# A change to a kernel

A Trainium2 kernel in raw Bass. Each change is traced through the code before it is run; then its result is given, and at the end why.

## The inputs

From the reference program:

~~~python
kernel_name = 'mk_gnn_resnorm_d2_gnn_r8_f70c3b'
~~~

The reference program's inputs, by name, type and shape:

~~~text
x: float32 [1250, 512]
src: int32 [21250]
dst: int32 [21250]
node_vec1: float32 [1250, 1]
L0_gnn_W1: float32 [512, 1024]
L0_gnn_b1: float32 [1024]
L0_gnn_W2: float32 [1024, 512]
L0_gnn_b2: float32 [512]
L0_gnn_eps: float32 [1]
L1_gnn_f_w1: float32 [64, 16]
L1_gnn_f_b1: float32 [16]
L1_gnn_f_w2: float32 [16, 16]
L1_gnn_f_b2: float32 [16]
L1_gnn_s1_w: float32 [4, 16, 512]
L1_gnn_s1_b: float32 [4, 512]
L1_gnn_b1_w: float32 [4, 16, 512]
L1_gnn_b1_b: float32 [4, 512]
L1_gnn_wq: float32 [4, 512, 512]
L1_gnn_bq: float32 [4, 512]
L1_gnn_wk: float32 [4, 512, 512]
L1_gnn_bk: float32 [4, 512]
L1_gnn_wv: float32 [4, 512, 512]
L1_gnn_bv: float32 [4, 512]
L1_gnn_wo: float32 [4, 512, 512]
L1_gnn_bo: float32 [4, 512]
L1_gnn_s2_w: float32 [4, 16, 512]
L1_gnn_s2_b: float32 [4, 512]
L1_gnn_b2_w: float32 [4, 16, 512]
L1_gnn_b2_b: float32 [4, 512]
L1_gnn_m_w1: float32 [4, 512, 512]
L1_gnn_m_b1: float32 [4, 512]
L1_gnn_m_w2: float32 [4, 512, 512]
L1_gnn_m_b2: float32 [4, 512]
~~~

## The kernel

This version passes the check below. Parts that the changes do not touch are left out, as marked.

~~~python
from contextlib import ExitStack
import numpy as np
import concourse.bass as bass
from concourse import mybir
ALU = mybir.AluOpType
ACT = mybir.ActivationFunctionType
AX = mybir.AxisListType
F32 = mybir.dt.float32
F32R = mybir.dt.float32r
BF16 = mybir.dt.bfloat16
F16 = mybir.dt.float16
I32 = mybir.dt.int32
P = 128
N = 1250
D = 512
E = 21250
H1 = 1024
L = 4
H = 4
KD = D // P
NT = -(-N // P)
NP = NT * P
ET = 125
NE = E // ET
HOT = 4
NEP = 2 * NE + 4
NOTHING = -1e30
LOWEST = -1e29
EPS = 1e-5
BANK = 512
ROUND = 12582912.0
TWO_PI = (6.28125, 0.0019353071693331003, 1.0253131677018246e-11)
GROUPS = [(0, 512), (512, 512), (1024, N - 1024)]
TILES_OF = [range(0, 4), range(4, 8), range(8, NT)]
NG = NT // 2
UNITS = [(g, h, s) for g in range(NG) for h in range(H) for s in range(2)]
def rows(t):
    return min(P, N - t * P)
ON_SCALAR = ("XT", "H", "M1", "T", "K")
ON_VECTOR = ("NB", "C1", "C2", "Y", "WO", "FS", "FB", "T", "M2", "Q", "K", "V")
STEPS = ("W", "OS", "QP", "N0", "SIN", "EXP", "AV", "S0")
MASK_PLACE = (0, 1, 2, 3, 4, 0, 2, 3, 4, 0)
def after(jobs, job, step):
    n = jobs.index(job) + 1
    return jobs[:n] + [step] + jobs[n:]
def l0_jobs():
    jobs = [("XT", t, 0) for t in range(NT)]
    jobs += [("NB", m, g) for g in range(3) for m in range(KD)]
    jobs += [("H", m, g) for g in range(3) for m in range(H1 // P)]
    for job, step in ((("H", 0, 2), "C2"), (("H", 1, 1), "C1")):
        for g in (2, 1, 0):
            jobs = after(jobs, job, (step, g, 0))
    jobs = after(jobs, ("H", 7, 0), ("SIN", 0, 0))
    jobs = after(jobs, ("H", 3, 1), ("EXP", 0, 0))
    return jobs
def turned_and_dense(product, dense, weights, norm0=False):
    jobs, late = [], int(norm0)
# ... lines 58 to 72 left out
def wo_m1_jobs():
    jobs = after(turned_and_dense("WO", "M1", "M1"), ("WO", 0, 0), ("AV", 0, 0))
    jobs = [("OS", t, 0) for t in range(2)] + jobs
    for t in range(2, NT):
        jobs.insert(jobs.index(("WO", t - 2, 0)), ("OS", t, 0))
    return after(jobs, ("M1", 1, 1), ("W", "M2", 0))
def qkv_jobs(product, norm0=False):
    jobs = turned_and_dense(product, "Q", "Q", norm0)
    jobs = after(jobs, ("Q", 1, 1), ("W", "K", 0))
    jobs += [("K", m, g) for g in range(3) for m in range(KD)]
    jobs = after(jobs, ("K", KD - 1, 1), ("W", "V", 0))
    jobs += [("V", t, 0) for t in range(NT)]
    jobs = after(jobs, ("V", NT - 3, 0), ("S0", 0, 0))
    for gh in range(2):
        jobs = after(jobs, ("V", 2 + gh, 0), ("QP", gh, 0))
    return jobs
def m2_last_jobs():
    return [("M2", t, 0) for t in range(NT)]
class Counts:
    def __init__(self, jobs, before=None):
        self.jobs, self.products, self.before = jobs, [], before
        first = before.next_bank if before else 0
        self.made, self.act_out, self.dve_out, self.bank = {}, {}, {}, {}
        made, act, dve = before.end if before else (0, 0, 0)
        for kind, a, b in jobs:
# ... lines 98 to 110 left out
    def eight_before(self, n):
        if n >= 8:
            return self.products[n - 8], self
        if self.before:
            return self.before.products[n - 8], self.before
        return None, self
class Now:
    def __init__(self, made, act, dve, block):
        self.made, self.act, self.dve, self.block = made, act, dve, block
def gnn_kernel(nc, x_in, src, dst, noise, W1, b1, W2, b2, eps0, f_w1, f_b1, f_w2, f_b2, s1_w, s1_b,
               b1_w, b1_b, wq, bq, wk, bk, wv, bv, wo, bo, s2_w, s2_b, b2_w, b2_b, m_w1, m_b1,
               m_w2, m_b2, out):
    l0 = Counts(l0_jobs())
# ... lines 124 to 130 left out
    U = len(UNITS)
    GH = NG * H
    def now(i, eng=None):
        values = [i * per[n] + start[n] for n in range(3)]
        if eng is not None:
            values = [eng.snap(value) for value in values]
        return Now(*values, i)
    def y_stats(t):
        return max(2 * t - 1, 0)
    def n0_stats(t):
        return min(2 * t + 2, 2 * NT - 1)
    zero_now = Now(0, 0, 0, -1)
    last = now(L - 1)
    W_IN_BLOCK = {"WO": 3, "M1": 4, "M2": 5, "Q": 6, "K": 7, "V": 8}
    def w_index(kind, block):
        return 6 * block + W_IN_BLOCK[kind]
    def w_parts(kind, block):
        return (6 + KD - 1) * block + W_IN_BLOCK[kind] + 1 + (KD - 1) * (W_IN_BLOCK[kind] >= W_IN_BLOCK["WO"])
    def w_place(kind):
        return (W_IN_BLOCK[kind] + 1) % 2
    def w_loads(kind, block):
        c = W_IN_BLOCK[kind]
        return 3 * block + ((c + 1) // 2 if c % 2 else c // 2 + 1)
    x_first = nc.dram_tensor("x_first", (NT * P, D), F32, kind="Internal").ap()
    mask_dram = nc.dram_tensor("mask_dram", (NT, P, NP), F32, kind="Internal").ap()
    with ExitStack() as ctx:
        def sb(name, shape, dt=F32):
            return ctx.enter_context(nc.sbuf_tensor(name, shape, dt))
        def sem(name):
            return ctx.enter_context(nc.semaphore(name))
        ident = sb("ident", [P, P])
# ... lines 162 to 166 left out
        half = sb("half", [P, 1])
        small = sb("small", [P, 2, 4])
        eps1 = sb("eps1", [P, 1])
        table = sb("table", [1, NT], I32)
        col_bias = sb("col_bias", [P, 3, KD])
        l0_bias = sb("l0_bias", [P, H1 // P])
        f_bias = sb("f_bias", [16, 2])
        SLAB = [("x", 20480), ("cond", 5024), ("q", 20480), ("kh", 40960), ("v", 20480), ("yp", 40960), ("q_parts", 4096), ("s_first", 5120),
# ... lines 175 to 178 left out
        for name, size in SLAB:
            offset[name] = base
            base += size
        def at(part, plus, name, shape, dt=F32):
            return nc.alloc_sbuf_tensor_at(name, shape, dt, offset=offset[part] + plus)
        x = at("x", 0, "x", [P, NT, D])
        cond = at("cond", 0, "cond", [96, N], F32R)
        q = at("q", 0, "q", [P, KD, N])
        kh = at("kh", 0, "kh", [P, 2, KD, NP], F32R)
# ... lines 188 to 197 left out
        def s_of(u):
            return s[0:rows(u % 2 + 2 * UNITS[u][0]), u % 2, :] if u else s_first[:]
# ... lines 200 to 203 left out
        relu_out = v[:, 0:2, :]
        counts = at("kh", 0, "counts", [P, NT, NP])
        phase = at("yp", 20480, "phase", [64, 2, N])
        xT = at("yp", 0, "xT", [P, KD, N])
        mask_out = at("yp", 20480, "mask_out", [P, 2, NP])
        mask_log = at("yp", 30720, "mask_log", [P, 2, NP])
        hidden = at("kh", 0, "hidden", [P, H1 // P, N])
        w1_l0 = at("w", 16384, "w1_l0", [P, KD, H1])
        w2_l0 = at("w", 0, "w2_l0", [P, H1 // P, D])
        x1 = at("v", 0, "x1", [P, NT, D])
        iota_n = at("yp", 0, "iota_n", [P, NP], F16)
# ... lines 215 to 219 left out
        tl_iota = at("yp", 20608, "tl_iota", [NT, NE])
        tl_i32 = at("yp", 21504, "tl_i32", [NT, NE], I32)
        parts = at("yp", 24896, "parts", [1, 3, NT])
        spans = at("yp", 24832, "spans", [P, 4])
        bounds = at("yp", 24576, "bounds", [NT, 4])
        edge_of = at("yp", 24640, "edge_of", [NT, 2])
        edge_of_i = at("yp", 24672, "edge_of_i", [NT, 2], I32)
# ... lines 227 to 231 left out
        ps = ctx.enter_context(nc.psum_tensor("ps", [P, 8, BANK], F32))
        ps_flat = ps[:].rearrange("p b c -> p (b c)")
        idx_in, x_in_s, small_in, noise_in = sem("idx_in"), sem("x_loaded"), sem("small_in"), sem("noise_in")
        w1_in, w2_in, b2_in = sem("w1_in"), sem("w2_in"), sem("b2_in")
        consts = sem("consts")
        idx_t, tiles_s = sem("idx_transposed"), sem("edge_tables")
# ... lines 238 to 242 left out
        made = sem("product_made")
        act_out, dve_out = sem("copied_by_scalar"), sem("copied_by_vector")
        stat_s, mv_ready, rstd_ready, ve_s, biased = (
            sem("stats_made"), sem("mean_var_ready"), sem("rstd_ready"), sem("ve"), sem("bias_added"))
        l0_twice, l0_ready = sem("x_twice"), sem("l0_normed")
        mask_ln, mask_dve, mask_ready, mask_saved = sem("mask_ln"), sem("mask_dve"), sem("mask_ready"), [sem(f"mask_saved_{n}") for n in range(2)]
        mask_in = [sem(f"mask_in_{n}") for n in range(5)]
        padded, tails_clear = sem("padding_cleared"), sem("tails_clear")
# ... lines 251 to 261 left out
        x1_saved, x1_in, x1_late, added, y_out, out_s = sem("x1_saved"), sem("x1_in"), sem("x1_late"), sem("x1_added"), sem("y_out"), sem("out_written")
        passed = sem("passed_waits")
        block = ctx.enter_context(nc.Block())
        CONSTS = 11
        QUADS_AT, BEFORE_AT = 2 ** 8, 2 ** 14
        TILES_DONE = 13
        def edge_tiles(eng, j):
            packed = eng.value_load(table[0:1, bass.ds(j, 1)], min_val=0, max_val=2 ** 24 - 1)
            first = eng.snap(packed & (QUADS_AT - 1)).with_bounds(min_val=0, max_val=NE - 1)
            quads = eng.snap((packed >> 8) & (BEFORE_AT // QUADS_AT - 1)).with_bounds(min_val=1, max_val=NE // HOT + 1)
            before = eng.snap(packed >> 14).with_bounds(min_val=0, max_val=NT * (NE // HOT + 1))
            return first, quads, before
        @block.sync
        def _(sp):
            for a, ind in enumerate((src, dst)):
                r = ind.rearrange("(t e) -> t e", e=ET)
                sp.dma_start(idx_rows[:, 2 * a, :], r[0:P]).then_inc(idx_in, 16)
                sp.dma_start(idx_rows[0:NE - P, 2 * a + 1, :], r[P:NE]).then_inc(idx_in, 16)
            sp.dma_start(f_mats[0:64, 0:16], f_w1[:, :]).then_inc(small_in, 16)
            sp.dma_start(f_mats[0:16, 16:32], f_w2[:, :]).then_inc(small_in, 16)
            sp.dma_start(f_bias[:, 0:1], f_b1.rearrange("(p o) -> p o", o=1)).then_inc(small_in, 16)
            sp.dma_start(f_bias[:, 1:2], f_b2.rearrange("(p o) -> p o", o=1)).then_inc(small_in, 16)
            sp.dma_start(eps1[:], eps0.rearrange("(o n) -> o n", o=1).broadcast_to([P, 1])).then_inc(small_in, 16)
            sp.dma_start(l0_bias[:], b1.rearrange("(m p) -> p m", p=P), allow_slow_non_contiguous=True).then_inc(small_in, 16)
            sp.dma_start(x[:, 0:NT - 1, :], x_in[0:(NT - 1) * P].rearrange("(t p) d -> p t d", p=P)).then_inc(x_in_s, 16)
            sp.dma_start(x[0:rows(NT - 1), NT - 1, :], x_in[(NT - 1) * P:N]).then_inc(x_in_s, 16)
            sp.dma_start(w1_l0[:], W1.rearrange("(k p) n -> p k n", p=P)).then_inc(w1_in, 16)
            sp.dma_start(w2_l0[:], W2.rearrange("(k p) n -> p k n", p=P)).then_inc(w2_in, 16)
            sp.dma_start(row_bias[:, 2, :], b2.rearrange("(o n) -> o n", o=1).broadcast_to([P, D])).then_inc(b2_in, 16)
            def load_col(n, b, i, s_):
                sp.dma_start(col_bias[:, n, :], b[i].rearrange("(m p) -> p m", p=P),
                             allow_slow_non_contiguous=True).then_inc(s_, 16)
            def load_row(n, b, i, s_):
                sp.dma_start(row_bias[:, n, :], b[bass.ds(i, 1)].broadcast_to([P, D])).then_inc(s_, 16)
            def load_film(i, sw, sb_, bw, bb):
                for c, (wt, bt) in enumerate(((sw, sb_), (bw, bb))):
                    for r in range(3):
                        sp.dma_start(film_raw[32 * r:32 * r + 16, c * D:(c + 1) * D], wt[i]).then_inc(film_in, 16)
                        sp.dma_start(film_raw[32 * r + 16:32 * r + 17, c * D:(c + 1) * D], bt[bass.ds(i, 1)]).then_inc(film_in, 16)
            def load_w(kind, wt, i):
                p = w_place(kind)
                sp.dma_start(w_raw[:, p, 1, :, :], wt[i].rearrange("(k p) n -> p k n", p=P)).then_inc(w_in[p], 16)
# ... lines 304 to 313 left out
            sp.dma_start(phase[0:32, 0, :], noise.rearrange("n o -> o n").broadcast_to([32, N])).then_inc(noise_in, 16)
            sp.wait_ge(padded, 2)
            load_film(0, s1_w, s1_b, b1_w, b1_b)
            sp.wait_ge(made, l0.end[0])
            load_w("Q", wq, 0)
            sp.wait_ge(l0_twice, 2 * NT)
            load_row(2, m_b2, 0, mb2_in)
# ... lines 321 to 324 left out
            def load_mask(t):
                sp.dma_start(masks[MASK_PLACE[t]][:], mask_dram[t]).then_inc(mask_in[MASK_PLACE[t]], 16)
            def attention_loads(jl, c, i):
                sp.wait_ge(made, c.made + jl.made["Q", KD - 1, 2])
                load_w("V", wv, i)
                load_mask(0)
                sp.wait_ge(made, c.made + jl.made["K", KD - 1, 2])
                load_w("WO", wo, i)
                load_mask(1)
            attention_loads(qkv0, zero_now, 0)
            def block_loads(c, more):
                i = c.block
                sp.wait_ge(film_ready, 2 * i + 1)
                load_film(i, s2_w, s2_b, b2_w, b2_b)
                sp.wait_ge(made, c.made)
                for t in range(2, NT):
                    if t >= 5:
                        old = max(n for n in range(t) if MASK_PLACE[n] == MASK_PLACE[t])
                        sp.wait_ge(masked, i * U + UNITS.index((old // 2, H - 1, old % 2)) + 1)
                    load_mask(t)
                sp.wait_ge(turned, i * U + U)
# ... lines 346 to 381 left out
        def _(pool):
# ... lines 383 to 385 left out
            nc.gpsimd.memset(edge[:, 1, :], -1.0).then_inc(consts, 1)
            pool.wait_ge(consts, 4)
            nc.gpsimd.affine_select(out=ident[:], in_=ident[:], compare_op=ALU.not_equal, fill=1.0, base=0,
                                    pattern=[[-1, P]], channel_multiplier=1).then_inc(consts, 1)
            nc.gpsimd.iota(iota_n[:], [[1, NP]], base=0, channel_multiplier=0,
                           allow_small_or_imprecise_dtypes=True).then_inc(consts, 1)
            nc.gpsimd.iota(tl_i32[:], [[1, NE]], base=0, channel_multiplier=0).then_inc(consts, 1)
            nc.gpsimd.iota(edge_of_i[:], [[P, 2]], base=0, channel_multiplier=P).then_inc(consts, 1)
            nc.gpsimd.memset(earlier[:], 1.0).then_inc(consts, 1)
            pool.wait_ge(consts, CONSTS - 2)
            nc.gpsimd.affine_select(out=earlier[:], in_=earlier[:], compare_op=ALU.is_gt, fill=0.0, base=0,
                                    pattern=[[1, NT]], channel_multiplier=-1).then_inc(consts, 1)
            nc.gpsimd.iota(rep[0:32, 0:1].bitcast(I32), [[0, 1]], base=1, channel_multiplier=1).then_inc(consts, 1)
            def rstd_of(t, n):
                R = rows(t)
                pool.wait_ge(mv_ready, n + 1)
                pool.sem_inc(passed)
                nc.gpsimd.tensor_scalar(ve[0:R, t:t + 1], mv[0:R, t, 1:2], EPS, None, ALU.add).then_inc(ve_s, 1)
                pool.wait_ge(ve_s, n + 1)
                nc.gpsimd.tensor_tensor(rstd[0:R, t:t + 1], ve[0:R, t:t + 1], half[0:R, :], ALU.pow).then_inc(rstd_ready, 1)
            def split_film(n):
                pool.wait_ge(film_in, (n + 1) * 12 * 16)
                pool.sem_inc(passed)
                nc.gpsimd.tensor_copy(film[:], film_raw[:]).then_inc(film_hi, 1)
                pool.wait_ge(film_hi, n + 1)
                nc.gpsimd.tensor_tensor(film[64:96, :], film_raw[64:96, :], film[64:96, :].bitcast(F32),
                                        ALU.subtract).then_inc(film_ready, 1)
                pool.wait_ge(film_ready, n + 1)
            pool.wait_ge(made, l0.made["NB", KD - 1, 2])
            pool.wait_ge(x_in_s, 32)
            pool.wait_ge(b2_in, 16)
            for t in range(NT):
                xt = x[0:rows(t), t, :]
                nc.gpsimd.tensor_tensor(xt, xt, xt, ALU.add).then_inc(l0_twice, 1)
                pool.wait_ge(l0_twice, 2 * t + 1)
                nc.gpsimd.tensor_tensor(xt, xt, row_bias[0:rows(t), 2, :], ALU.add).then_inc(l0_twice, 1)
            pool.wait_ge(made, l0.made["C2", 2, 0])
            nc.gpsimd.memset(film_raw[:], 0.0).then_inc(padded, 1)
            pool.wait_ge(padded, 1)
            nc.gpsimd.affine_select(out=film_raw[0:32, 0:D], in_=film_raw[0:32, 0:D], compare_op=ALU.not_equal, fill=1.0,
                                    base=-17, pattern=[[0, D]], channel_multiplier=1).then_inc(padded, 1)
# ... lines 427 to 432 left out
            def add_bias(t, jl, c, row):
                R = rows(t)
                pool.wait_ge(dve_out, c.dve + jl.dve_out["FS", t, 0])
                nc.gpsimd.tensor_tensor(x[0:R, t, :], x[0:R, t, :], row_bias[0:R, row, :], ALU.add).then_inc(biased, 1)
            pool.wait_ge(x1_saved, 16 * NT)
            pool.wait_ge(bo_in, 16)
            for t in range(NT):
                add_bias(t, qkv0, zero_now, 1)
            def split_head_outputs(t, i):
                tile = slice(t * P, t * P + rows(t))
                pool.wait_ge(o_high, i * NT + t + 1)
                nc.gpsimd.tensor_tensor(kh[:, 1, :, tile], q[:, :, tile], kh[:, 0, :, tile].bitcast(F32),
                                        ALU.subtract).then_inc(o_ready, 1)
            def pool_block(c, more):
                i = c.block
# ... lines 448 to 459 left out
                if more:
                    pool.wait_ge(made, c.made + wo_m1.made["FB", NT - 1, 0])
                    split_film(2 * i + 2)
                    pool.wait_ge(bo_in, i * 16 + 32)
                    for t in range(NT + 1):
                        if t < NT:
# ... lines 466 to 471 left out
            for t in (*range(2, NT), 0, 1):
                R = rows(t)
                if t == 2:
                    pool.wait_ge(x1_in, 16 * (NT - 2))
                elif t == 0:
                    pool.wait_ge(x1_late, 32)
                pool.wait_ge(biased, 2 * L * NT)
                nc.gpsimd.tensor_tensor(x[0:R, t, :], x[0:R, t, :], x1[0:R, t, :], ALU.add).then_inc(added, 1)
            for t in range(NT):
                rstd_of(t, (2 * L + 1) * NT + t)
        @block.scalar
        def _(act):
            act.wait_ge(tiles_s, TILES_DONE)
            with act.Fori(0, NT // 2) as jj:
                for place in range(2):
                    j = act.snap(jj * 2 + place)
                    _, quads, before = edge_tiles(act, j)
                    act.wait_ge(hot_used, (before + quads) * HOT + HOT)
                    nc.scalar.copy(counts[:, :, bass.ds(j * P, P)],
                                   ps_flat[:, BANK * 3 * place:BANK * 3 * place + NP].rearrange("p (i d) -> p i d", d=P)
                                   ).then_inc(counts_out, 1)
            for t in range(NT):
                R = rows(t)
                act.wait_ge(made, l0.made["XT", t, 0])
                nc.scalar.copy(xT[:, :, t * P:t * P + R],
                               ps[:, l0.bank["XT", t, 0], :].rearrange("p (k r) -> p k r", r=P)[:, :, 0:R]).then_inc(act_out, 1)
            for t in range(NT):
                act.wait_ge(mask_dve, 2 * t + 1)
                nc.scalar.activation(mask_log[:, t % 2, :], mask_log[:, t % 2, :], ACT.Ln).then_inc(mask_ln, 1)
            for kind, a, b in l0.jobs:
# ... lines 502 to 510 left out
                if (a, b) == (0, 0):
                    act.wait_ge(mask_ready, NT)
                act.wait_ge(made, l0.made[kind, a, b])
                c0, cn = GROUPS[b]
                nc.scalar.activation(hidden[:, a, c0:c0 + cn], ps[:, l0.bank[kind, a, b], 0:cn], ACT.Relu,
                                     bias=l0_bias[:, a:a + 1]).then_inc(act_out, 1)
            def q_part(gh, i, queries_out=None):
                g, h = gh // H, gh % H
                wd = rows(2 * g) + rows(2 * g + 1)
                if gh < 2:
                    act.wait_ge(dve_out, queries_out)
                else:
                    act.wait_ge(scored, i * U + 2 * gh - 2)
                nc.scalar.copy(q_parts[:, gh % 2, 0, 0:wd], q[:, h, g * 2 * P:g * 2 * P + wd]).then_inc(q_high, 1)
            def split_head_outputs(t, i):
                R = rows(t)
                act.wait_ge(head_out, i * GH + (t // 2 + 1) * H)
                nc.scalar.copy(kh[:, 0, :, t * P:t * P + R], q[:, :, t * P:t * P + R]).then_inc(o_high, 1)
            def exp(u, i):
                g, h, k = UNITS[u]
                R = rows(2 * g + k)
                act.wait_ge(negm_s, i * U + u + 1)
                nc.scalar.activation(s_of(u), s_of(u), ACT.Exp, bias=small[0:R, u % 2, 1:2],
                                     accum_out=small[0:R, u % 2, 2:3]).then_inc(exp_done, 1)
            def products(jl, c, norm):
                for kind, a, b in jl.jobs:
# ... lines 537 to 548 left out
                    elif kind in ON_SCALAR:
                        act.wait_ge(made, c.made + jl.made[kind, a, b])
                        bank = ps[:, jl.bank[kind, a, b], :]
                        if kind == "T":
                            R = rows(a)
# ... lines 554 to 572 left out
            def attention(c):
                i = c.block
                for u, (g, h, k) in enumerate(UNITS):
# ... lines 576 to 584 left out
                    R = rows(2 * g + k)
# ... lines 586 to 603 left out
        def _(dve):
            step = [0]
            def chain(ins):
                step[0] += 1
                ins.then_inc(dv, 1)
                dve.wait_ge(dv, step[0])
# ... lines 610 to 620 left out
            dve.wait_ge(idx_t, 1)
            nc.vector.tensor_copy(edge[:, 0, 0:NE], ps[0:ET, 0, 0:NE]).then_inc(tiles_s, 1)
            nc.vector.tensor_copy(edge[:, 1, 0:NE], ps[0:ET, 1, 0:NE]).then_inc(tiles_s, 1)
            for a in range(2):
                nc.vector.tensor_copy(tl[:, a, :], ps[0:NT, 2 + a, 0:NE]).then_inc(tiles_s, 1)
            chain(nc.vector.tensor_copy(tl_iota[:], tl_i32[:]))
            chain(nc.vector.tensor_copy(edge_of[:], edge_of_i[:]))
            dve.wait_ge(tiles_s, 12)
            nc.vector.tensor_scalar(rel[:, 0, :], tl[:, 1, :], edge_of[:, 0:1], None, ALU.is_ge)
            chain(nc.vector.tensor_scalar(rel[:, 1, :], tl[:, 0, :], edge_of[:, 1:2], None, ALU.is_lt))
# ... lines 631 to 641 left out
            chain(nc.vector.tensor_scalar(beyond, beyond, 0.25, 0.375, ALU.mult, ALU.add))
            nc.vector.tensor_scalar(beyond, beyond, ROUND, ROUND, ALU.add, ALU.subtract).then_inc(bounds_ready, 1)
            dve.wait_ge(bounds_turned, 1)
            chain(nc.vector.tensor_copy(parts[:], ps[0:1, 4, 0:3 * NT].rearrange("p (a j) -> p a j", j=NT)))
            chain(nc.vector.scalar_tensor_tensor(parts[:, 0, :], parts[:, 1, :], float(QUADS_AT), parts[:, 0, :], ALU.mult, ALU.add))
            nc.vector.scalar_tensor_tensor(table[:], parts[:, 2, :], float(BEFORE_AT), parts[:, 0, :], ALU.mult, ALU.add).then_inc(tiles_s, 1)
            dve.wait_ge(small_in, 16 * 6)
            chain(nc.vector.tensor_scalar(eps1[:], eps1[:], 1.0, None, ALU.add))
            dve.wait_ge(tiles_s, TILES_DONE)
            dve.sem_inc(hot_used, HOT)
            with dve.Fori(0, NT // 2) as jj:
                blocks = [(dve.snap((jj * 2 + n) * P), *edge_tiles(dve, jj * 2 + n)) for n in range(2)]
                for block_start, first, quads, before in blocks:
                    with dve.Fori(0, quads) as k:
                        t = dve.snap(first + k * HOT)
                        n = dve.snap((before + k) * HOT)
                        for m in range(HOT):
# ... lines 659 to 661 left out
                            nc.vector.tensor_scalar(hot[0:ET, m, NP:NP + P], iota_n[0:ET, bass.ds(block_start, P)],
                                                    edge[:, 1, bass.ds(t + m, 1)], None, ALU.is_equal).then_inc(hot_ready, 1)
            def stats_begin(t):
                nc.vector.bn_stats(stat6[0:rows(t), t, :], x[0:rows(t), t, :]).then_inc(stat_s, 1)
            def stats_end(t, n):
                R = rows(t)
                dve.wait_ge(stat_s, n + 1)
                dve.sem_inc(passed)
                nc.vector.bn_aggr(mv[0:R, t, :], stat6[0:R, t, :]).then_inc(mv_ready, 1)
            def stats(t, n):
                stats_begin(t)
                stats_end(t, n)
            def mask_tile(t):
                if t == 0:
                    dve.wait_ge(counts_out, NT + 2)
                if t >= 2:
                    dve.wait_ge(mask_saved[t % 2], 16 * (t // 2))
                nc.vector.tensor_scalar(mask_log[:, t % 2, :], counts[:, t, :], 1.0, None, ALU.max).then_inc(mask_dve, 1)
                nc.vector.tensor_scalar(mask_out[:, t % 2, :], counts[:, t, :], 0.5, NOTHING, ALU.is_lt,
                                        ALU.mult).then_inc(mask_dve, 1)
                dve.wait_ge(mask_dve, 2 * t + 2)
                dve.wait_ge(mask_ln, t + 1)
                nc.vector.tensor_tensor(mask_out[:, t % 2, :], mask_out[:, t % 2, :], mask_log[:, t % 2, :],
                                        ALU.add).then_inc(mask_ready, 1)
# ... lines 686 to 701 left out
            def silu():
                dve.wait_ge(dve_out, l0.dve_out["C1", 2, 0])
                dve.sem_inc(cond_dve, 1)
                dve.wait_ge(cond_act, 3)
                chain(nc.vector.tensor_scalar(emb[0:16, 1, :], emb[0:16, 1, :], 1.0, None, ALU.add))
                chain(nc.vector.reciprocal(emb[0:16, 1, :], emb[0:16, 1, :]))
                nc.vector.tensor_tensor(emb[0:16, 2, :], emb[0:16, 0, :], emb[0:16, 1, :], ALU.mult).then_inc(cond_dve, 1)
                chain(nc.vector.memset(emb[0:32, 3, :], 1.0))
            def condition_parts():
                dve.wait_ge(dve_out, l0.dve_out["C2", 2, 0])
                nc.vector.tensor_copy(cond[0:32, :], emb[0:32, 3, :]).then_inc(cond_dve, 1)
                dve.wait_ge(cond_dve, 5)
                nc.vector.tensor_copy(cond[64:96, :], emb[0:32, 3, :]).then_inc(cond_dve, 1)
                nc.vector.tensor_tensor(cond[32:64, :], emb[0:32, 3, :], cond[0:32, :].bitcast(F32),
                                        ALU.subtract).then_inc(cond_dve, 1)
                dve.wait_ge(cond_dve, 7)
# ... lines 718 to 743 left out
            def q_part(gh, i):
                g, h = gh // H, gh % H
                wd = rows(2 * g) + rows(2 * g + 1)
                dve.wait_ge(q_high, i * GH + gh + 1)
                nc.vector.tensor_tensor(q_parts[:, gh % 2, 1, 0:wd], q[:, h, g * 2 * P:g * 2 * P + wd],
                                        q_parts[:, gh % 2, 0, 0:wd].bitcast(F32), ALU.subtract).then_inc(q_ready, 1)
            def mask(u, i):
                g, h, k = UNITS[u]
                t = 2 * g + k
                R = rows(t)
# ... lines 754 to 766 left out
            def head_output(gh, i):
                g, h = gh // H, gh % H
                wd = rows(2 * g) + rows(2 * g + 1)
                dve.wait_ge(summed, i * GH + gh + 1)
                dve.wait_ge(pT_out, i * U + 2 * gh + 2)
                nc.vector.tensor_tensor(q[:, h, g * 2 * P:g * 2 * P + wd], ps[:, 6 + gh % 2, 0:wd],
                                        pT[:, gh % 2, NT, 0:wd], ALU.mult).then_inc(head_out, 1)
            def products(jl, c, norm):
                before = (norm + 1) * NT
                for kind, a, b in jl.jobs:
                    R = rows(a) if kind in ("Y", "N0", "T", "V", "WO", "M2") else P
# ... lines 778 to 861 left out
            def last_norm(t):
                R = rows(t)
                dve.wait_ge(rstd_ready, (2 * L + 1) * NT + t + 1)
                nc.vector.tensor_scalar(x[0:R, t, :], x[0:R, t, :], mv[0:R, t, 0:1], rstd[0:R, t:t + 1],
                                        ALU.subtract, ALU.mult).then_inc(y_out, 1)
            def norm_tile(jl, c, n, a, n_next):
                R = rows(a)
# ... lines 869 to 883 left out
            def attention(c):
                i = c.block
                for u, (g, h, k) in enumerate(UNITS):
                    R = rows(2 * g + k)
# ... lines 888 to 895 left out
                    nc.vector.tensor_scalar(rep[0:R, :], ident[0:R, :], 0.0, small[0:R, u % 2, 3:4], ALU.mult,
                                            ALU.add).then_inc(rep_ready, 1)
                    if u + 1 < U:
                        mask(u + 1, i)
# ... lines 900 to 903 left out
                    if 1 <= u - U // 2 <= KD:
                        p, kk = w_place("WO"), u - U // 2 - 1
                        dve.wait_ge(w_high, w_parts("WO", i) - KD + 1 + kk)
                        nc.vector.tensor_tensor(w[:, p, 1, kk, :], w_raw[:, p, 1, kk, :], w[:, p, 0, kk, :].bitcast(F32),
                                                ALU.subtract).then_inc(w_ready, 1)
            products(qkv0, zero_now, 0)
            with dve.Fori(0, L - 1) as i:
# ... lines 911 to 918 left out
        @block.tensor
        def _(pe):
            mm = nc.tensor.matmul
            pe.wait_ge(consts, 6)
            pe.wait_ge(tiles_s, 8)
            for a in range(2):
                nc.tensor.transpose(ps[0:ET, a, 0:P], idx_f[:, 2 * a, :], ident[:])
                nc.tensor.transpose(ps[0:ET, a, P:NE], idx_f[0:NE - P, 2 * a + 1, :], ident[0:NE - P, 0:NE - P])
            for a in range(2):
                nc.tensor.transpose(ps[0:NT, 2 + a, 0:P], span[:, a, :], ident[:])
                mine = nc.tensor.transpose(ps[0:NT, 2 + a, P:NE], span[0:NE - P, 2 + a, :], ident[0:NE - P, 0:NE - P])
            mine.then_inc(idx_t, 1)
            pe.wait_ge(consts, CONSTS)
            pe.wait_ge(bounds_ready, 1)
            for a, (value, onto) in enumerate(((0, ident), (1, ident), (1, earlier))):
                mine = mm(ps[0:1, 4, a * NT:(a + 1) * NT], bounds[:, value:value + 1], onto[0:NT, 0:NT], start=True, stop=True)
            mine.then_inc(bounds_turned, 1)
            pe.wait_ge(tiles_s, TILES_DONE)
            def count_block(j, place, quads, before):
                pe.wait_ge(counts_out, j + 1)
                def quad(n, first):
                    for m in range(HOT):
                        pe.wait_ge(hot_ready, n + m + 1)
                        for i in range(NT):
                            c0 = place * 3 * BANK + i * P
                            mine = mm(ps_flat[:, c0:c0 + P], hot[0:ET, m, i * P:(i + 1) * P], hot[0:ET, m, NP:NP + P],
                                      start=first and m == 0 and i % 4 == 0, stop=True, skip_group_check=True)
                        mine.then_inc(hot_used, 1)
                quad(pe.snap(before * HOT), True)
                with pe.Fori(1, quads) as k:
                    quad(pe.snap((before + k) * HOT), False)
# ... lines 950 to 952 left out
                for place, (quads, before) in enumerate(blocks):
                    count_block(jj * 2 + place, place, quads, before)
            pe.wait_ge(counts_out, NT + 2)
            pe.wait_ge(x_in_s, 32)
            def bank_of(jl, key, c):
                old, its = jl.eight_before(jl.products.index(key))
                if old in its.dve_out:
                    pe.wait_ge(dve_out, c.dve + its.dve_out[old])
                elif old is not None:
                    pe.wait_ge(act_out, c.act + its.act_out[old])
                return ps[:, jl.bank[key], :]
            for kind, a, b in l0.jobs:
                if kind in STEPS:
                    continue
                bank = bank_of(l0, (kind, a, b), zero_now)
                if kind == "XT":
                    R = rows(a)
                    for k in range(KD):
                        mine = nc.tensor.transpose(bank[:, k * P:k * P + R], x[0:R, a, k * P:(k + 1) * P], ident[0:R, 0:R])
                elif kind == "NB":
                    c0, cn = GROUPS[b]
                    for k in range(NT):
                        R = rows(k)
                        mine = mm(bank[:, 0:cn], x[0:R, k, a * P:(a + 1) * P], counts[0:R, k, c0:c0 + cn],
                                  start=(k == 0), stop=(k == NT - 1))
                elif kind == "C1":
                    pe.wait_ge(cond_act, 2)
                    pe.wait_ge(small_in, 16 * 6)
                    c0, cn = GROUPS[a]
# ... lines 982 to 986 left out
                elif kind == "H":
                    c0, cn = GROUPS[b]
                    if a == 0:
                        pe.wait_ge(w1_in, 16)
                        pe.wait_ge(dve_out, l0.dve_out["NB", KD - 1, b])
                    for k in range(KD):
                        mine = mm(bank[:, 0:cn], w1_l0[:, k, a * P:(a + 1) * P], q[:, k, c0:c0 + cn],
                                  start=(k == 0), stop=(k == KD - 1))
                mine.then_inc(made, 1)
            PARTS = ((1, 0), (0, 1), (0, 0))
            def three_passes(to, left, right, first=True, final=True):
                for n, (a, b) in enumerate(PARTS):
                    mine = mm(to, left(a), right(b), start=first and n == 0, stop=final and n == 2)
                return mine
            def scores(u, i):
                g, h, k = UNITS[u]
                R = rows(2 * g + k)
                gh = u // 2
                if k == 0:
                    pe.wait_ge(q_ready, i * GH + gh + 1)
                if u >= 1:
                    pe.wait_ge(masked, i * U + u)
                for b, (c0, cn) in enumerate(((0, 512), (512, 512), (1024, 256))):
                    mine = three_passes(ps[0:R, b, 0:cn], lambda n: q_parts[:, gh % 2, n, k * P:k * P + R],
                                        lambda n: kh[:, n, h, c0:c0 + cn])
                mine.then_inc(scored, 1)
            def weigh(gh, part, i):
                g, h = gh // H, gh % H
                wd = rows(2 * g) + rows(2 * g + 1)
                if part == 0:
                    pe.wait_ge(pT_out, i * U + 2 * gh + 2)
                    if gh >= 2:
                        pe.wait_ge(head_out, i * GH + gh - 1)
                for t in range(5 * part, 5 * part + 5):
                    mine = mm(ps[:, 6 + gh % 2, 0:wd], v[:, t, h * P:(h + 1) * P], pT[:, gh % 2, t, 0:wd],
                              start=(t == 0), stop=(t == NT - 1))
                if part == 1:
                    mine.then_inc(summed, 1)
            def products(jl, c, norm):
                for kind, a, b in jl.jobs:
# ... lines 1027 to 1038 left out
                    if kind in ("FS", "FB"):
                        R = rows(a)
# ... lines 1041 to 1046 left out
                    elif kind == "Y":
                        R = rows(a)
# ... lines 1049 to 1054 left out
                    elif kind == "T":
                        R = rows(a)
# ... lines 1057 to 1070 left out
                    else:
                        R = rows(a)
# ... lines 1073 to 1084 left out
            def attention(c):
                i = c.block
                pe.wait_ge(dve_out, c.dve)
                for u, (g, h, k) in enumerate(UNITS):
                    R = rows(2 * g + k)
# ... lines 1090 to 1110 left out
_INS = ['x', 'src', 'dst', 'node_vec1', 'L0_gnn_W1', 'L0_gnn_b1', 'L0_gnn_W2', 'L0_gnn_b2', 'L0_gnn_eps',
# ... lines 1112 to 1115 left out
def kernel(**inputs):
# ... lines 1117 to 1122 left out
    for name in _INS:
        a = _np.ascontiguousarray(inputs[name])
        arrays[f"in_{name}_dram"] = a
        args.append(nc.dram_tensor(f"in_{name}_dram", a.shape, _mybir.dt.from_np(a.dtype), kind="ExternalInput").ap())
    args.append(nc.dram_tensor("out_dram", (N, D), F32, kind="ExternalOutput").ap())
# ... lines 1128 to 1131 left out
~~~

## The check

Each version is built for the chip and then run in the instruction-level simulator with its race detector on. The run must end, and the outputs must be finite and agree with the reference within bounds. A version can fail by a data race, a semaphore race, a deadlock, NaN or inf, wrong values, a read of memory that it has not written, or a refusal by the build. The simulator fills memory that was never written with NaN and refuses most reads of bytes that still belong to an earlier tile.

## Change 1, to the kernel above

~~~diff
--- before.py
+++ after.py
@@ -167,7 +167,7 @@
         half = sb("half", [P, 1])
         small = sb("small", [P, 2, 4])
         eps1 = sb("eps1", [P, 1])
-        table = sb("table", [1, NT], I32)
+        table = sb("table", [1, NT + 1], I32)
         col_bias = sb("col_bias", [P, 3, KD])
         l0_bias = sb("l0_bias", [P, H1 // P])
         f_bias = sb("f_bias", [16, 2])
@@ -204,11 +204,14 @@
         relu_out = v[:, 0:2, :]
         counts = at("kh", 0, "counts", [P, NT, NP])
         phase = at("yp", 20480, "phase", [64, 2, N])
-        xT = at("yp", 0, "xT", [P, KD, N])
+        xT = at("q", 0, "xT", [P, KD, N])
+        x_high = at("w", 0, "x_high", [P, NT, D], F32R)
+        x_low = at("x", 0, "x_low", [P, NT, D], F32R)
+        counts_r = at("kh", 0, "counts_r", [P, NT, NP], F32R)
         mask_out = at("yp", 20480, "mask_out", [P, 2, NP])
         mask_log = at("yp", 30720, "mask_log", [P, 2, NP])
         hidden = at("kh", 0, "hidden", [P, H1 // P, N])
-        w1_l0 = at("w", 16384, "w1_l0", [P, KD, H1])
+        w1_l0 = at("w", 20480, "w1_l0", [P, KD, H1])
         w2_l0 = at("w", 0, "w2_l0", [P, H1 // P, D])
         x1 = at("v", 0, "x1", [P, NT, D])
         iota_n = at("yp", 0, "iota_n", [P, NP], F16)
@@ -220,6 +223,7 @@
         tl_iota = at("yp", 20608, "tl_iota", [NT, NE])
         tl_i32 = at("yp", 21504, "tl_i32", [NT, NE], I32)
         parts = at("yp", 24896, "parts", [1, 3, NT])
+        most = at("yp", 25024, "most", [1, 1])
         spans = at("yp", 24832, "spans", [P, 4])
         bounds = at("yp", 24576, "bounds", [NT, 4])
         edge_of = at("yp", 24640, "edge_of", [NT, 2])
@@ -244,6 +248,7 @@
         act_out, dve_out = sem("copied_by_scalar"), sem("copied_by_vector")
         stat_s, mv_ready, rstd_ready, ve_s, biased = (
             sem("stats_made"), sem("mean_var_ready"), sem("rstd_ready"), sem("ve"), sem("bias_added"))
+        x_high_done, x_split, x_whole = sem("x_high"), sem("x_split"), sem("x_whole_again")
         l0_twice, l0_ready = sem("x_twice"), sem("l0_normed")
         mask_ln, mask_dve, mask_ready, mask_saved = sem("mask_ln"), sem("mask_dve"), sem("mask_ready"), [sem(f"mask_saved_{n}") for n in range(2)]
         mask_in = [sem(f"mask_in_{n}") for n in range(5)]
@@ -262,6 +267,7 @@
         x1_saved, x1_in, x1_late, added, y_out, out_s = sem("x1_saved"), sem("x1_in"), sem("x1_late"), sem("x1_added"), sem("y_out"), sem("out_written")
         passed = sem("passed_waits")
         block = ctx.enter_context(nc.Block())
+        EXACT = 4096
         CONSTS = 11
         QUADS_AT, BEFORE_AT = 2 ** 8, 2 ** 14
         TILES_DONE = 13
@@ -277,16 +283,15 @@
                 r = ind.rearrange("(t e) -> t e", e=ET)
                 sp.dma_start(idx_rows[:, 2 * a, :], r[0:P]).then_inc(idx_in, 16)
                 sp.dma_start(idx_rows[0:NE - P, 2 * a + 1, :], r[P:NE]).then_inc(idx_in, 16)
+            sp.dma_start(x[:, 0:NT - 1, :], x_in[0:(NT - 1) * P].rearrange("(t p) d -> p t d", p=P)).then_inc(x_in_s, 16)
+            sp.dma_start(x[0:rows(NT - 1), NT - 1, :], x_in[(NT - 1) * P:N]).then_inc(x_in_s, 16)
             sp.dma_start(f_mats[0:64, 0:16], f_w1[:, :]).then_inc(small_in, 16)
             sp.dma_start(f_mats[0:16, 16:32], f_w2[:, :]).then_inc(small_in, 16)
             sp.dma_start(f_bias[:, 0:1], f_b1.rearrange("(p o) -> p o", o=1)).then_inc(small_in, 16)
             sp.dma_start(f_bias[:, 1:2], f_b2.rearrange("(p o) -> p o", o=1)).then_inc(small_in, 16)
             sp.dma_start(eps1[:], eps0.rearrange("(o n) -> o n", o=1).broadcast_to([P, 1])).then_inc(small_in, 16)
             sp.dma_start(l0_bias[:], b1.rearrange("(m p) -> p m", p=P), allow_slow_non_contiguous=True).then_inc(small_in, 16)
-            sp.dma_start(x[:, 0:NT - 1, :], x_in[0:(NT - 1) * P].rearrange("(t p) d -> p t d", p=P)).then_inc(x_in_s, 16)
-            sp.dma_start(x[0:rows(NT - 1), NT - 1, :], x_in[(NT - 1) * P:N]).then_inc(x_in_s, 16)
             sp.dma_start(w1_l0[:], W1.rearrange("(k p) n -> p k n", p=P)).then_inc(w1_in, 16)
-            sp.dma_start(w2_l0[:], W2.rearrange("(k p) n -> p k n", p=P)).then_inc(w2_in, 16)
             sp.dma_start(row_bias[:, 2, :], b2.rearrange("(o n) -> o n", o=1).broadcast_to([P, D])).then_inc(b2_in, 16)
             def load_col(n, b, i, s_):
                 sp.dma_start(col_bias[:, n, :], b[i].rearrange("(m p) -> p m", p=P),
@@ -314,6 +319,8 @@
             sp.dma_start(phase[0:32, 0, :], noise.rearrange("n o -> o n").broadcast_to([32, N])).then_inc(noise_in, 16)
             sp.wait_ge(padded, 2)
             load_film(0, s1_w, s1_b, b1_w, b1_b)
+            sp.wait_ge(x_whole, NT)
+            sp.dma_start(w2_l0[:], W2.rearrange("(k p) n -> p k n", p=P)).then_inc(w2_in, 16)
             sp.wait_ge(made, l0.end[0])
             load_w("Q", wq, 0)
             sp.wait_ge(l0_twice, 2 * NT)
@@ -411,11 +418,21 @@
                 nc.gpsimd.tensor_tensor(film[64:96, :], film_raw[64:96, :], film[64:96, :].bitcast(F32),
                                         ALU.subtract).then_inc(film_ready, 1)
                 pool.wait_ge(film_ready, n + 1)
+            pool.wait_ge(made, l0.made["XT", NT - 1, 0])
+            pool.wait_ge(x_high_done, 2)
+            for R, t0, t1 in ((P, 0, NT - 1), (rows(NT - 1), NT - 1, NT)):
+                nc.gpsimd.tensor_tensor(x_low[0:R, t0:t1, :], x[0:R, t0:t1, :], x_high[0:R, t0:t1, :].bitcast(F32),
+                                        ALU.subtract).then_inc(x_split, 1)
             pool.wait_ge(made, l0.made["NB", KD - 1, 2])
             pool.wait_ge(x_in_s, 32)
             pool.wait_ge(b2_in, 16)
             for t in range(NT):
                 xt = x[0:rows(t), t, :]
+                nc.gpsimd.tensor_tensor(xt, xt, x_high[0:rows(t), t, :].bitcast(F32), ALU.add).then_inc(x_whole, 1)
+            for t in range(NT):
+                xt = x[0:rows(t), t, :]
+                if t == 0:
+                    pool.wait_ge(x_whole, NT)
                 nc.gpsimd.tensor_tensor(xt, xt, xt, ALU.add).then_inc(l0_twice, 1)
                 pool.wait_ge(l0_twice, 2 * t + 1)
                 nc.gpsimd.tensor_tensor(xt, xt, row_bias[0:rows(t), 2, :], ALU.add).then_inc(l0_twice, 1)
@@ -481,6 +498,14 @@
                 rstd_of(t, (2 * L + 1) * NT + t)
         @block.scalar
         def _(act):
+            for t in range(NT):
+                R = rows(t)
+                act.wait_ge(made, l0.made["XT", t, 0])
+                nc.scalar.copy(xT[:, :, t * P:t * P + R],
+                               ps[:, l0.bank["XT", t, 0], :].rearrange("p (k r) -> p k r", r=P)[:, :, 0:R]).then_inc(act_out, 1)
+            act.wait_ge(x_in_s, 32)
+            for R, t0, t1 in ((P, 0, NT - 1), (rows(NT - 1), NT - 1, NT)):
+                nc.scalar.copy(x_high[0:R, t0:t1, :], x[0:R, t0:t1, :]).then_inc(x_high_done, 1)
             act.wait_ge(tiles_s, TILES_DONE)
             with act.Fori(0, NT // 2) as jj:
                 for place in range(2):
@@ -490,11 +515,6 @@
                     nc.scalar.copy(counts[:, :, bass.ds(j * P, P)],
                                    ps_flat[:, BANK * 3 * place:BANK * 3 * place + NP].rearrange("p (i d) -> p i d", d=P)
                                    ).then_inc(counts_out, 1)
-            for t in range(NT):
-                R = rows(t)
-                act.wait_ge(made, l0.made["XT", t, 0])
-                nc.scalar.copy(xT[:, :, t * P:t * P + R],
-                               ps[:, l0.bank["XT", t, 0], :].rearrange("p (k r) -> p k r", r=P)[:, :, 0:R]).then_inc(act_out, 1)
             for t in range(NT):
                 act.wait_ge(mask_dve, 2 * t + 1)
                 nc.scalar.activation(mask_log[:, t % 2, :], mask_log[:, t % 2, :], ACT.Ln).then_inc(mask_ln, 1)
@@ -644,7 +664,9 @@
             dve.wait_ge(bounds_turned, 1)
             chain(nc.vector.tensor_copy(parts[:], ps[0:1, 4, 0:3 * NT].rearrange("p (a j) -> p a j", j=NT)))
             chain(nc.vector.scalar_tensor_tensor(parts[:, 0, :], parts[:, 1, :], float(QUADS_AT), parts[:, 0, :], ALU.mult, ALU.add))
-            nc.vector.scalar_tensor_tensor(table[:], parts[:, 2, :], float(BEFORE_AT), parts[:, 0, :], ALU.mult, ALU.add).then_inc(tiles_s, 1)
+            chain(nc.vector.tensor_reduce(most[:], parts[:, 1, :], AX.X, ALU.max))
+            chain(nc.vector.tensor_copy(table[:, NT:NT + 1], most[:]))
+            nc.vector.scalar_tensor_tensor(table[:, 0:NT], parts[:, 2, :], float(BEFORE_AT), parts[:, 0, :], ALU.mult, ALU.add).then_inc(tiles_s, 1)
             dve.wait_ge(small_in, 16 * 6)
             chain(nc.vector.tensor_scalar(eps1[:], eps1[:], 1.0, None, ALU.add))
             dve.wait_ge(tiles_s, TILES_DONE)
@@ -919,6 +941,13 @@
         @block.tensor
         def _(pe):
             mm = nc.tensor.matmul
+            def bank_of(jl, key, c):
+                old, its = jl.eight_before(jl.products.index(key))
+                if old in its.dve_out:
+                    pe.wait_ge(dve_out, c.dve + its.dve_out[old])
+                elif old is not None:
+                    pe.wait_ge(act_out, c.act + its.act_out[old])
+                return ps[:, jl.bank[key], :]
             pe.wait_ge(consts, 6)
             pe.wait_ge(tiles_s, 8)
             for a in range(2):
@@ -934,6 +963,14 @@
                 mine = mm(ps[0:1, 4, a * NT:(a + 1) * NT], bounds[:, value:value + 1], onto[0:NT, 0:NT], start=True, stop=True)
             mine.then_inc(bounds_turned, 1)
             pe.wait_ge(tiles_s, TILES_DONE)
+            pe.wait_ge(x_in_s, 32)
+            for t in range(NT):
+                R = rows(t)
+                bank = bank_of(l0, ("XT", t, 0), zero_now)
+                for k in range(KD):
+                    mine = nc.tensor.transpose(bank[:, k * P:k * P + R], x[0:R, t, k * P:(k + 1) * P], ident[0:R, 0:R])
+                mine.then_inc(made, 1)
+            pe.wait_ge(act_out, NT)
             def count_block(j, place, quads, before):
                 pe.wait_ge(counts_out, j + 1)
                 def quad(n, first):
@@ -953,29 +990,28 @@
                 for place, (quads, before) in enumerate(blocks):
                     count_block(jj * 2 + place, place, quads, before)
             pe.wait_ge(counts_out, NT + 2)
-            pe.wait_ge(x_in_s, 32)
-            def bank_of(jl, key, c):
-                old, its = jl.eight_before(jl.products.index(key))
-                if old in its.dve_out:
-                    pe.wait_ge(dve_out, c.dve + its.dve_out[old])
-                elif old is not None:
-                    pe.wait_ge(act_out, c.act + its.act_out[old])
-                return ps[:, jl.bank[key], :]
+            pe.wait_ge(x_split, 2)
+            def neighbour_sums(left, right):
+                for kind, a, b in l0.jobs:
+                    if kind == "NB":
+                        c0, cn = GROUPS[b]
+                        bank = bank_of(l0, (kind, a, b), zero_now)
+                        for n in range(2):
+                            for k in range(NT):
+                                R = rows(k)
+                                mine = mm(bank[:, 0:cn], left[n](R, k)[:, a * P:(a + 1) * P], right[0:R, k, c0:c0 + cn],
+                                          start=(n == 0 and k == 0), stop=(n == 1 and k == NT - 1))
+                        mine.then_inc(made, 1)
+            most_quads = pe.value_load(table[0:1, NT:NT + 1], min_val=1, max_val=NE // HOT + 1)
+            with pe.If(most_quads <= EXACT // (HOT * ET)):
+                neighbour_sums((lambda R, k: x_low[0:R, k, :], lambda R, k: x_high[0:R, k, :]), counts_r)
+            with pe.Else():
+                neighbour_sums((lambda R, k: x[0:R, k, :], lambda R, k: x_high[0:R, k, :].bitcast(F32)), counts)
             for kind, a, b in l0.jobs:
-                if kind in STEPS:
+                if kind in STEPS or kind in ("XT", "NB"):
                     continue
                 bank = bank_of(l0, (kind, a, b), zero_now)
-                if kind == "XT":
-                    R = rows(a)
-                    for k in range(KD):
-                        mine = nc.tensor.transpose(bank[:, k * P:k * P + R], x[0:R, a, k * P:(k + 1) * P], ident[0:R, 0:R])
-                elif kind == "NB":
-                    c0, cn = GROUPS[b]
-                    for k in range(NT):
-                        R = rows(k)
-                        mine = mm(bank[:, 0:cn], x[0:R, k, a * P:(a + 1) * P], counts[0:R, k, c0:c0 + cn],
-                                  start=(k == 0), stop=(k == NT - 1))
-                elif kind == "C1":
+                if kind == "C1":
                     pe.wait_ge(cond_act, 2)
                     pe.wait_ge(small_in, 16 * 6)
                     c0, cn = GROUPS[a]
~~~

### Trace

1. The diff, in order.
   - `table` grows to [1, NT + 1].
   - `xT` moves from yp 0 to q 0.
   - `x_high` is new at w 0, `x_low` over x, and `counts_r` over kh.
   - `w1_l0` moves from w 16384 to w 20480.
   - `most` is new at yp 25024.
   - Semaphores `x_high_done`, `x_split` and `x_whole` and the constant EXACT are new.
   - SP loads x earlier, and loads `w2_l0` after `x_whole`.
   - Pool makes `x_low`, and later rebuilds x.
   - Scalar does the XT copies first, then `x_high`.
   - Vector writes `most` and `table[:, NT]`.
   - PE does XT before counting, then NB in two passes under If/Else.

2. Sizes. `x_high` takes 10*512*4 = 20480 bytes, so it spans w 0..20480. `w1_l0` takes 4*1024*4 = 16384, so it spans w 20480..36864. `w2_l0` takes 16384 and lies inside the `x_high` bytes. `xT` takes 4*1250*4 = 20000, inside q's 20480. `parts` spans yp 24896..25016, and `most` spans 25024..25028. The table grows by 4 bytes.

3. Is w 0..20480 free when Scalar writes `x_high`? In the passing code both weight loads went to w 0..32768 with no wait at the start, so no early table lives there. The old `w2_l0` load is gone from that place. Free.

4. Does `w1_l0` past w 32768 hit a neighbour? The entry for w in SLAB and what follows it are left out, so the last 4096 bytes cannot be placed. If `film_raw` stood there, its memset after C2 would spoil weights still read by H(1..7, 2). The printed lines do not show this; it remains open.

5. Is q free when `xT` is written? The copies wait for `made`, and PE starts XT only after `tiles_s` reaches 13, when the index transposes are finished. `iota_n` sits at yp 0 and is still live, which explains the move away from yp. Where `hot` and `edge` live is left out. Vector's NB output goes to q at [a, c0:c0+cn]; `xT` has the same [KD, N] shape, so a single in-place operation reads and writes matching elements. That body is not printed.

6. PE banks in XT. t = 0..7 take banks 0..7, and t = 8, 9 take banks 0, 1 with `bank_of` waiting for `act_out` 1 and 2. Banks 0 to 3 held the index transposes and bank 4 the bounds; Vector reads all of them before the thirteenth `tiles_s` increment (8, then 12, then 13). PE waits for 13. Then `pe.wait_ge(act_out, NT)` precedes counting into banks 0..2 and 3..5, so no copy is still reading there.

7. Can this order deadlock? Scalar's first waits are `made` 1..10, which PE provides without needing anything later from Scalar. PE's wait for `act_out` 10 is met by those copies. Scalar then waits `x_in_s` 32, whose DMAs were issued early, and reaches the counting copies. The removed XT loop after counting takes no other wait with it. PE's `x_in_s` wait moved up with XT, ahead of the first read. No cycle.

8. Splitting x. Scalar writes `x_high` in two instructions, `x_high_done` = 2. Pool waits for `made` of XT 9 and for `x_high_done` 2, so both readers of x, the transposes and the copies, are complete before `x_low` overwrites it. Its output and first input are the same bytes, element for element. Rows 98..127 of the last tile are never touched: R is 98 there.

9. NB on PE. `pe.wait_ge(x_split, 2)` covers `x_low` and, through Pool's wait, `x_high`. `counts_out` NT + 2 covers the counts; the initial increment of 2 is in unprinted lines and is unchanged. NB products have indices 10..21. The first waits for the XT copy with index 2, already done. Index 18 waits for Vector's drain of index 10, and index 21 for 13. Each group has start at n = 0, k = 0 and stop at n = 1, k = 9, with 20 matmuls in one bank and no other group inside. One `made` per product in either branch gives 12 on both paths.

10. The branch. `most` is the maximum of `parts[:, 1, :]`, the quad counts; the preceding packing changes only row 0. Each step is chained, then `tiles_s` 13 follows, and PE's load comes after that wait. EXACT // 500 = 8. About 2125 edges per block over 125-edge tiles gives some 17 to 19 tiles, 5 quads, so the F32R branch is likely. At most 8 quads is 4000 edges, so a count stays an integer under 4096. Else reads the same x bytes as F32 plus `x_high` bitcast, both valid.

11. Are operands legal? Both F32R branch operands are F32R; the moving width is 512 or 226, within a bank. The counts were written under the F32 name, with small integer values. Whether a builder rule follows that alias the Trainium skill does not say. Pool touches only SBUF, as it must.

12. Numbers. `x_high` plus the F32R residual keeps nearly all of x, and products with exact counts add in fp32. Rebuilding `x_low + x_high` loses at most the residual's rounding.

13. Rebuild. Pool waits for `made` of the last NB, when all PE reads of `x_low` and `x_high` have completed, since matmuls complete in order. The ten adds raise `x_whole`; at t = 0 Pool waits for 10 before doubling. The later pairs t = 1..9 follow that wait as well. The `l0_twice` waits, 2t + 1, stay right.

14. `w2_l0`. SP waits `x_whole` 10 before writing w 0..16384, so the last reader of `x_high` is done. Pool makes `x_whole` before `padded`, which SP awaits earlier; `padded` needs C2, which needs neither W2 nor anything later from SP. Q's load at w 8192..16384 waits for `l0.end`. That point does not itself wait for the W2 load, but Q's load was already behind this same condition. Readers of W2 before it, if any, are unprinted.

15. Is that last point a race? `w_raw` place 0, part 1 would span w 8192..16384 if w is [2, 2, KD, D]. No l0 job kind uses W2 in the printed loop except possibly in omitted parts (C1, C2, Y); the Y product can only be in a later list. In the passing code the same load waits for the same count, so the unchanged l0 ending must be what frees these bytes, or the aliasing is laid out differently. W2's issue is still earlier in SP's stream than Q's load, but its completion before Q's write is not visible. It remains a minor unknown.

16. Weighing. Every printed order closes: split, branch, rebuild, banks, counts. The riskiest new access is the in-place `x_low` write, closed by `pool.wait_ge(x_high_done, 2)` together with the `made` wait. The open places are the tail of `w1_l0` and the unprinted slab layout. The forecast is a pass, with those as the doubt.

Verdict before the run: it passes the check (chance of passing: 69 in 100).

### Result

The version read memory that it had not written, or went out of bounds.

~~~text
RuntimeError: Attempt to read data for sbuf tensor counts_r_75 (id: 46) accessed memory that's potentially conflicting with
  - counts_70 (line 183, 
~~~

## Trying a fix

The message is cut after `(line 183,`. Its reader is `counts_r_75`, and the owner of the conflicting bytes is `counts_70`. Scalar's counting copies fill kh through `counts`; the first moving operand in the If branch reads those bytes through `counts_r`, a separate allocation that nothing writes. The added `counts_r` line set this off. Waiting cannot repair it: writer and reader need one allocation. Writing `counts_r` and making `counts` its F32 view supplies that for the mask and Else too, and gives the matmul an operand produced as F32R. The same slip waits in x: Pool writes `x_low` over it, yet the Else branch and the rebuild read `x`. Both must read `x_low` through an F32 bitcast; the rebuild's output then hands the bytes back to `x`.

~~~diff
--- before.py
+++ after.py
@@ -203,10 +203,10 @@
         row_bias = at("row_bias", 0, "row_bias_t", [P, 3, D])
         relu_out = v[:, 0:2, :]
-        counts = at("kh", 0, "counts", [P, NT, NP])
+        counts_r = at("kh", 0, "counts_r", [P, NT, NP], F32R)
+        counts = counts_r[:].bitcast(F32)
         phase = at("yp", 20480, "phase", [64, 2, N])
         xT = at("q", 0, "xT", [P, KD, N])
         x_high = at("w", 0, "x_high", [P, NT, D], F32R)
         x_low = at("x", 0, "x_low", [P, NT, D], F32R)
-        counts_r = at("kh", 0, "counts_r", [P, NT, NP], F32R)
         mask_out = at("yp", 20480, "mask_out", [P, 2, NP])
         mask_log = at("yp", 30720, "mask_log", [P, 2, NP])
@@ -429,5 +429,6 @@
             for t in range(NT):
                 xt = x[0:rows(t), t, :]
-                nc.gpsimd.tensor_tensor(xt, xt, x_high[0:rows(t), t, :].bitcast(F32), ALU.add).then_inc(x_whole, 1)
+                nc.gpsimd.tensor_tensor(xt, x_low[0:rows(t), t, :].bitcast(F32), x_high[0:rows(t), t, :].bitcast(F32),
+                                        ALU.add).then_inc(x_whole, 1)
             for t in range(NT):
                 xt = x[0:rows(t), t, :]
@@ -513,5 +514,5 @@
                     _, quads, before = edge_tiles(act, j)
                     act.wait_ge(hot_used, (before + quads) * HOT + HOT)
-                    nc.scalar.copy(counts[:, :, bass.ds(j * P, P)],
+                    nc.scalar.copy(counts_r[:, :, bass.ds(j * P, P)],
                                    ps_flat[:, BANK * 3 * place:BANK * 3 * place + NP].rearrange("p (i d) -> p i d", d=P)
                                    ).then_inc(counts_out, 1)
@@ -1007,5 +1008,5 @@
                 neighbour_sums((lambda R, k: x_low[0:R, k, :], lambda R, k: x_high[0:R, k, :]), counts_r)
             with pe.Else():
-                neighbour_sums((lambda R, k: x[0:R, k, :], lambda R, k: x_high[0:R, k, :].bitcast(F32)), counts)
+                neighbour_sums((lambda R, k: x_low[0:R, k, :].bitcast(F32), lambda R, k: x_high[0:R, k, :].bitcast(F32)), counts)
             for kind, a, b in l0.jobs:
                 if kind in STEPS or kind in ("XT", "NB"):
~~~

Counts and the split x are now read through the allocation that last wrote them, and no semaphore count or byte total changes. Counts up to 4096 survive the F32R write; a larger single count in the Else case could be rounded, which these edges should not reach. Left over are slicing of the bitcast view, the unprinted NB drain that mixes `xT` and `q`, and the tail of `w1_l0`. A pass is more likely than not. Chance of passing: 71 in 100.

The patched version passed the check.

The run confirms that the single `counts_r` allocation passes, but not on a chip, where it was not run. Address and order stay the same, and counts within the change's own bound `EXACT` should keep their values, so the patch mainly quiets the check. If an F32R write rounds larger counts, it gives up Else's guard for them, because Scalar now writes F32R on both paths; that copy is the place to mend. The hunks on `x_low` were not tested alone. Only the If branch reads `counts_r`, so the message shows that the failing run took that branch; the pass therefore does not test the Else hunk on the same inputs.

## Why change 1 failed

The deciding rule comes from the check: most reads must use the tensor under which the bytes were last written, and a semaphore wait does not transfer them. Before the change the copies, the mask and the matmuls all used one name.

For this fault only the checker objects. By the code, both names give the same address and shape, and `pe.wait_ge(counts_out, NT + 2)` orders the copies before the read. A chip was not run.

The trace in hindsight. Step 11 held the fact and let it go: "The counts were written under the F32 name". It then asked about a builder rule instead of the stated check on bytes that belong to another tensor. Searching the printed code for a write to `counts_r` finds none, while `x_high` and `x_low` each have a writer.

Step 10 said that Else reads "the same x bytes as F32 plus `x_high` bitcast, both valid". That is false under the same rule, since Pool had last written those bytes as `x_low`. Step 13 counted the rebuild's semaphores and missed that `nc.gpsimd.tensor_tensor(xt, xt, x_high...` reads `x` after `x_low`. The refusal came in the If branch, where the Else read does not run, and before the rebuild; the patched version has neither read.

Steps 14 and 15 placed `w_raw` at w 8192..16384. No printed line places `w_raw` in that slab part, so the race raised there rested on an assumption. The place was also wrong: `w_place("Q")` is (6 + 1) % 2 = 1, not 0, so under the assumed layout Q's load would span w 24576..32768, outside `w2_l0`.

To carry over. When a change adds a second tensor at an offset already in use, list for each read the name under which those bytes were last written. For most reads a dtype view of live data needs `bitcast` of the written tensor, because this simulator refuses most reads through a second, unwritten name even when semaphores order them.
